# A change to a kernel

A Trainium2 kernel in raw Bass. Each change is traced through the code before it is run; then its result is given, and at the end why.

## The inputs

From the reference program:

~~~python
kernel_name = 'mk_gnn_resnorm_d1_gnn_r32_1c1727'
_drawn_inputs = setup_inputs
def setup_inputs(seed: int=0):
    np.random.seed(seed)
    _w = jnp.asarray
    def _rec_inputs():
        import jax
        import jax.numpy as jnp
        _gk = jax.random.key(seed)
        x = -0.001812 + 1 * jax.random.normal(jax.random.fold_in(_gk, 1), (3125, 32), jnp.float32)
        _s = jax.random.randint(jax.random.fold_in(_gk, 2), (25000,), 0, 3125, jnp.int32)
        _d = jax.random.randint(jax.random.fold_in(_gk, 3), (25000,), 0, 3125, jnp.int32)
        _loop = jnp.arange(3125, dtype=jnp.int32)
        src = jnp.concatenate([_s, _d, _loop])
        dst = jnp.concatenate([_d, _s, _loop])
        _o = jnp.argsort(dst, stable=True)
        src = src[_o]
        dst = dst[_o]
        edge_attr_10 = jax.random.uniform(jax.random.fold_in(_gk, 12), (53125, 10), jnp.float32, 0.0, 0.999998)
        edge_attr_3 = 0.00158508 + 0.999651 * jax.random.normal(jax.random.fold_in(_gk, 13), (53125, 3), jnp.float32)
        edge_weight = jax.random.uniform(jax.random.fold_in(_gk, 14), (53125,), jnp.float32, 0.0, 0.999997)
        return (x, src, dst, edge_attr_10, edge_attr_3, edge_weight)
    x, src, dst, edge_attr_10, edge_attr_3, edge_weight = _rec_inputs()
    def _L0_gnn_setup():
        import jax, jax.numpy as jnp
        import numpy as np
        SQRT3 = 3.0 ** 0.5
        def _mlp(emb, w1, w2):
            h = jax.nn.relu(emb @ w1 / jnp.sqrt(jnp.float32(w1.shape[0])))
            return h @ w2 / jnp.sqrt(jnp.float32(w2.shape[0]))
        key = jax.random.key(seed)
        ks = jax.random.split(key, 10)
        N, E = (10000, 5000)
        x = jax.random.normal(ks[0], (N, 32), jnp.float32)
        edge_src = jax.random.randint(ks[1], (E,), 0, N)
        edge_dst = jax.random.randint(ks[2], (E,), 0, N)
        edge_vec = jax.random.normal(ks[3], (E, 3), jnp.float32)
        emb = jax.random.uniform(ks[4], (E, 10), jnp.float32)
        norm = jax.random.uniform(ks[5], (E,), jnp.float32)
        fc1_w1 = jax.random.normal(ks[6], (10, 16), jnp.float32)
        fc1_w2 = jax.random.normal(ks[7], (16, 512), jnp.float32)
        fc2_w1 = jax.random.normal(ks[8], (10, 16), jnp.float32)
        fc2_w2 = jax.random.normal(ks[9], (16, 384), jnp.float32)
        return dict(x=x, edge_src=edge_src, edge_dst=edge_dst, edge_vec=edge_vec, emb=emb, norm=norm, num_nodes=N, fc1_w1=fc1_w1, fc1_w2=fc1_w2, fc2_w1=fc2_w1, fc2_w2=fc2_w2)
    _L0_gnn_all = _L0_gnn_setup()
    _L0_gnn_in = {k: v for k, v in _L0_gnn_all.items() if k in ('fc1_w1', 'fc1_w2', 'fc2_w1', 'fc2_w2')}
    del _L0_gnn_all
    return {'x': x, 'src': src, 'dst': dst, 'edge_attr_10': edge_attr_10, 'edge_attr_3': edge_attr_3, 'edge_weight': edge_weight, 'L0_gnn_fc1_w1': _L0_gnn_in['fc1_w1'], 'L0_gnn_fc1_w2': _L0_gnn_in['fc1_w2'], 'L0_gnn_fc2_w1': _L0_gnn_in['fc2_w1'], 'L0_gnn_fc2_w2': _L0_gnn_in['fc2_w2']}
def setup_inputs(seed=0):
    import zlib
    import numpy as np
    out = dict(_drawn_inputs(seed))
    spreads = {}
    factors = {}
    for name, (base, spread) in spreads.items():
        noise = np.random.default_rng([zlib.crc32(name.encode()), seed]).standard_normal(out[name].shape)
        drawn = base * np.exp(spread * noise) if base else spread * noise
        out[name] = jnp.asarray(drawn.astype(out[name].dtype))
    for name, factor in factors.items():
        out[name] = (out[name] * factor).astype(out[name].dtype)
    return out
~~~

## The kernel

This version passes the check below. Parts that the changes do not touch are left out, as marked.

~~~python
import math
from contextlib import ExitStack
import concourse.bass as bass
from concourse import mybir
F32 = mybir.dt.float32
BF16 = mybir.dt.bfloat16
I32 = mybir.dt.int32
ALU = mybir.AluOpType
ACT = mybir.ActivationFunctionType
AX = mybir.AxisListType
N = 3125
E = 53125
D = 32
TE = 128
T = 4
BE = TE * T
NB = -(-E // BE)
EP = NB * BE
TILES = NB * T
WIN = 42
PARTS = 3
OH = 10
P = 125
NT = N // P
OC = 40
HID = 10
SB = 12
SUPERS = -(-NB // SB)
CHUNK = 32 * NT
CA = 16
TA = CA * T
HALVES = ((0, 13), (13, NT))
SQRT3 = math.sqrt(3.0)
EPS = 1e-5
def program(nc, xp, xt, src_t, dst_t, base_t, bases_row, emb, vec_t, wgt, w1, w2a, w2b, out):
    ctx = ExitStack()
    with ctx:
        def sb(name, shape, dt=F32):
            return ctx.enter_context(nc.sbuf_tensor(name, shape, dt))
        def sem(name):
            return ctx.enter_context(nc.semaphore(name))
# ... lines 42 to 61 left out
        no_rows = sb("no_rows", [WIN, PARTS, D], BF16)
        src_i = sb("src_i", [128, TILES], I32)
        dst_i = sb("dst_i", [128, TILES], I32)
        dst_f = sb("dst_f", [128, TILES])
        base_i = sb("base_i", [128, NB], I32)
        base_f = sb("base_f", [128, NB])
        bases = sb("bases", [1, NB], I32)
        place = sb("place", [128, TILES], BF16)
        wgt_s = sb("wgt_s", [128, TILES])
        r4 = sb("r4", [128, TILES, 4])
        ext = sb("ext", [128, 1])
        misfits = sb("misfits", [1, 1], I32)
        e_dram = nc.dram_tensor("e_dram", (PARTS, NB * HID, BE), BF16, kind="Internal").ap()
        x_dram = nc.dram_tensor("x_dram", (PARTS, N + WIN, D), BF16, kind="Internal").ap()
        xs_r = [sb(f"xs{n}", [128, T, D]) for n in range(4)]
        window_r = [sb(f"window{n}", [WIN, PARTS, D], BF16) for n in range(3)]
        oh_r = [sb(f"oh{n}", [128, T, WIN], BF16) for n in range(OH)]
        oht_r = [sb(f"oht{n}", [WIN, BE], BF16) for n in range(2)]
        emb_r = [sb(f"emb{n}", [96, BE], BF16) for n in range(3)]
        e_in = sb("e_in", [SB * HID, BE])
        e_rest = sb("e_rest", [SB * HID, BE])
        e_part = sb("e_part", [SB * HID, PARTS, BE], BF16)
        fe_r = [sb(f"fe{n}", [128, T, 4, 32]) for n in range(2)]
        along_r = [sb(f"along{n}", [128, T, 3, 16]) for n in range(2)]
        f_r = [sb(f"f{n}", [128, BE]) for n in range(2)]
        h1_r = [sb(f"h1_{n}", [128, BE]) for n in range(2)]
        h2_r = [sb(f"h2_{n}", [128, BE]) for n in range(3)]
        p_s = sb("p_s", [128, 4, BE])
        z_s = sb("z_s", [128, 4, BE])
        u_r = [sb(f"u{n}", [128, BE]) for n in range(2)]
        v_s = sb("v_s", [128, BE], BF16)
        m1 = sb("m1", [128, T, 4, 16])
        m2 = sb("m2", [128, T, 2, 16])
        gsc = sb("gsc", [128, T, 16])
        m4 = sb("m4", [128, T, 3, 8])
        m5_r = [sb(f"m5_{n}", [128, T, 3, 8]) for n in range(2)]
        ohs_r = [sb(f"ohs{n}", [128, T, WIN]) for n in range(2)]
        acc = sb("acc", [128, 4 * CHUNK])
        eo_all = sb("eo_all", [128, NB, T, OC])
        late = eo_all[:].rearrange("p b t c -> p (b t c)")
        at = [20 * T * OC]
        def early(rows, size):
            first = at[0]
            at[0] += size
            assert at[0] <= NB * T * OC
            return late[0:rows, first:first + size]
        xt_s = early(P, NT * D).rearrange("p (m c) -> p m c", m=NT)
        x_rest = early(P, NT * D).rearrange("p (m c) -> p m c", m=NT)
        x_part = early(P, PARTS * NT * D // 2).bitcast(BF16).rearrange("p (n m c) -> p n m c", n=PARTS, m=NT)
        vt = early(128, 3 * TILES).rearrange("p (e k) -> p e k", k=3)
        n2_t = early(128, TILES)
        nrm_t = early(128, TILES)
        inv_t = early(128, TILES)
        tmp_t = early(128, TILES)
        place_f = early(128, TILES)
        bad = early(128, TILES)
        w1_s = early(96, 2 * 128).rearrange("p (n c) -> p n c", n=2)
        w1_mid = early(96, 128).bitcast(BF16).rearrange("p (n c) -> p n c", n=2)
        w2a_s = early(128, 2 * 128).rearrange("p (n c) -> p n c", n=2)
        xd = sb("xd", [128, T, D])
        dst_w = sb("dst_w", [128, T])
        eo_s = z_s[:, 0, 0:T * D].rearrange("p (t d) -> p t d", t=T)
        oh_w = z_s[:, 1:3, :].rearrange("p a e -> p (a e)")[:, 0:T * P].rearrange("p (t m) -> p t m", t=T)
        centre = sb("centre", [128, D])
        xt_n = sb("xt_n", [128, CHUNK])
        yn = sb("yn", [128, NT, D])
        sq = sb("sq", [128, NT, D])
        st = sb("st", [128, 6, NT])
        ps = ctx.enter_context(nc.psum_tensor("ps", [128, 8, 512], F32))
        f_ps = ps[:, 4, :]
        s2_ps = ps[:, 5, :]
        h1_ps = ps[:, 5, :]
        rows_ps = ps[:, 4, 0:T * D].rearrange("p (t d) -> p t d", t=T)
        h2_ps = ps[:, 6, :]
        v_ps = ps[:, 7, :]
        node_ps = ps[:, 6, 0:WIN]
        oht_ps = ps[0:WIN, 6, :].bitcast(BF16)[:, 0:BE]
        turned_ps = ps[:, 7, :]
        last_ps = ps[:, 0, :]
        src_loaded = sem("src_loaded")
        xt_loaded = sem("xt_loaded")
        vect_loaded = sem("vect_loaded")
        dst_loaded = sem("dst_loaded")
        bases_loaded = sem("bases_loaded")
        weights_loaded = sem("weights_loaded")
        wgt_loaded = sem("wgt_loaded")
        nodes_loaded = sem("nodes_loaded")
        pool_consts = sem("pool_consts")
        zeroed = sem("zeroed")
        acc_zeroed = sem("acc_zeroed")
        setup_step = sem("setup_step")
        consts_ready = sem("consts_ready")
        rep_step = sem("rep_step")
        misfit_parts = sem("misfit_parts")
        misfit_sum = sem("misfit_sum")
        misfits_ready = sem("misfits_ready")
        warm_set = sem("warm_set")
        n2_ready = sem("n2_ready")
        r4_step = sem("r4_step")
        norm_ready = sem("norm_ready")
        x_part_ready = sem("x_part_ready")
        x_rest_ready = sem("x_rest_ready")
        x_stored = sem("x_stored")
        weights_ready = sem("weights_ready")
        place_ready = sem("place_ready")
        r4_ready = sem("r4_ready")
        gathered = [sem(f"gathered{n}") for n in range(4)]
        rows_final = sem("rows_final")
        dst_gathered = sem("dst_gathered")
        window_loaded = [sem(f"window_loaded{n}") for n in range(3)]
        emb_loaded = [sem(f"emb_loaded{n}") for n in range(3)]
        e_loaded = sem("e_loaded")
        e_part_ready = sem("e_part_ready")
        e_rest_ready = sem("e_rest_ready")
        e_stored = sem("e_stored")
        emb_zeroed = sem("emb_zeroed")
        oh_made = sem("oh_made")
        oht_turned = sem("oht_turned")
        oht_copied = sem("oht_copied")
        rows_done = sem("rows_done")
        rows_copied = sem("rows_copied")
        fe_copied = sem("fe_copied")
        directed = sem("directed")
        along_done = sem("along_done")
        f_turned = sem("f_turned")
        f_copied = sem("f_copied")
        h1_done = sem("h1_done")
        h2_done = sem("h2_done")
        h1_ready = sem("h1_ready")
        h2_ready = sem("h2_ready")
        g_done = sem("g_done")
        p_done = sem("p_done")
        s1_step = sem("s1_step")
        v_step = sem("v_step")
        rep_done = sem("rep_done")
        z_done = sem("z_done")
        s2_done = sem("s2_done")
        u_ready = sem("u_ready")
        tr_done = sem("tr_done")
        fin_step = sem("fin_step")
        gsc_done = sem("gsc_done")
        tanh_done = sem("tanh_done")
        vec_step = sem("vec_step")
        e_free = sem("e_free")
        weighed = sem("weighed")
        eo_done = sem("eo_done")
        ohs_ready = sem("ohs_ready")
        node_done = sem("node_done")
        acc_done = sem("acc_done")
        fb_step = sem("fb_step")
        fb_turn = sem("fb_turn")
        fb_oh = sem("fb_oh")
        fb_mm = sem("fb_mm")
        sums_ready = sem("sums_ready")
        nodes_summed = sem("nodes_summed")
        nodes_turned = sem("nodes_turned")
        squared = sem("squared")
        ln_step = sem("ln_step")
        var_ready = sem("var_ready")
        std_ready = sem("std_ready")
        y_ready = sem("y_ready")
        stored = sem("stored")
        block = ctx.enter_context(nc.Block())
        def real(m):
            return 0 <= m < NB
        STEPS = range(-5, NB + 1)
        @block.sync
        def _(sp):
            def load_window(m):
                if m >= 3:
                    sp.wait_ge(rows_done, m - 2)
                base = sp.value_load(bases[0:1, m:m + 1], min_val=0, max_val=N - 1)
                sp.dma_start(window_r[m % 3][:], x_dram[:, bass.ds(base, WIN), :].rearrange("n m c -> m n c")
                             ).then_inc(window_loaded[m % 3], 16)
            def load_emb(m):
                sp.wait_ge(e_stored, 16 * (m // SB + 1))
                if m >= 3:
                    sp.wait_ge(h2_done, m - 2)
                for first in (0, 32, 64):
                    sp.dma_start(emb_r[m % 3][first:first + PARTS * HID], e_dram[:, m * HID:m * HID + HID, :]
                                 ).then_inc(emb_loaded[m % 3], 16)
            def load_super(q):
                rows = min(SB, NB - SB * q) * HID
                if q >= 1:
                    sp.wait_ge(e_part_ready, PARTS * q)
                sp.dma_start(e_in[0:rows], emb[SB * HID * q:SB * HID * q + rows, :]).then_inc(e_loaded, 16)
            def store_super(q):
                rows = min(SB, NB - SB * q) * HID
                sp.wait_ge(e_part_ready, PARTS * (q + 1))
                sp.dma_start(e_dram[:, SB * HID * q:SB * HID * q + rows, :].rearrange("n r e -> r n e"), e_part[0:rows]
                             ).then_inc(e_stored, 16)
            sp.dma_start(src_i[:, 0:TA], src_t[:, 0:TA]).then_inc(src_loaded, 16)
            sp.dma_start(xt_s, xp.rearrange("(p m) c -> p m c", p=P)).then_inc(xt_loaded, 16)
            load_super(0)
            sp.dma_start(bases[:], bases_row).then_inc(bases_loaded, 16)
            sp.dma_start(w1_s, w1).then_inc(weights_loaded, 16)
            sp.dma_start(w2a_s, w2a).then_inc(weights_loaded, 16)
            sp.dma_start(w_z[:].rearrange("p n c -> p (n c)"), w2b).then_inc(weights_loaded, 16)
            sp.wait_ge(zeroed, 1)
            sp.dma_start(x_dram[:, N:N + WIN, :].rearrange("n m c -> m n c"), no_rows[:]).then_inc(x_stored, 16)
            for n in range(PARTS):
                sp.wait_ge(x_part_ready, n + 1)
                sp.dma_start(x_dram[n, 0:N, :].rearrange("(p m) c -> p m c", p=P), x_part[:, n, :, :]).then_inc(x_stored, 16)
            sp.wait_ge(bases_loaded, 16)
            sp.wait_ge(x_stored, 64)
            load_window(0)
            load_window(1)
            sp.wait_ge(emb_zeroed, 3)
            load_window(2)
            load_emb(1)
            load_window(3)
            sp.dma_start(vt[:, TA:TILES, :], vec_t[:, TA:TILES, :]).then_inc(vect_loaded, 16)
            sp.dma_start(src_i[:, TA:TILES], src_t[:, TA:TILES]).then_inc(src_loaded, 16)
            load_emb(2)
            sp.dma_start(wgt_s[:], wgt).then_inc(wgt_loaded, 16)
            for i in STEPS:
                if i == 3:
                    sp.dma_start(xt_n[:], xt).then_inc(nodes_loaded, 16)
                if real(i + 5) and i + 5 >= 4:
                    load_window(i + 5)
                if i >= 1 and i % SB == 1 and i // SB + 1 < SUPERS:
                    load_super(i // SB + 1)
                if i >= 6 and i % SB == 6 and i // SB + 1 < SUPERS:
                    store_super(i // SB + 1)
                if real(i + 3) and i + 3 >= 3:
                    load_emb(i + 3)
            sp.wait_ge(y_ready, 1)
            first, end = HALVES[0]
            sp.dma_start(out.rearrange("(p m) d -> p m d", p=P)[:, first:end, :], yn[0:P, first:end, :]).then_inc(stored, 16)
            sp.wait_ge(stored, 32)
        @block.gpsimd
        def _(pool):
            def gather(m, first, end):
                n = m % 4
                if first == 0 and m >= 4:
                    pool.wait_ge(fe_copied, m - 3)
                if first == 0 and m == CA:
                    pool.wait_ge(src_loaded, 32)
                for t in range(first, end):
                    nc.gpsimd.indirect_dma_start(
                        xs_r[n][:, t, :], None, xp, bass.IndirectOffsetOnAxis(src_i[:, m * T + t:m * T + t + 1], axis=0)
                    ).then_inc(gathered[n], 16)
            def rows_at_destinations(m):
                if m >= 1:
                    pool.wait_ge(rows_final, m)
                for t in range(T):
                    nc.gpsimd.indirect_dma_start(
                        xd[:, t, :], None, xp, bass.IndirectOffsetOnAxis(dst_i[:, m * T + t:m * T + t + 1], axis=0)
                    ).then_inc(dst_gathered, 16)
                pool.wait_ge(dst_gathered, 16 * T * (m + 1))
                pool.wait_ge(rows_copied, m + 1)
                nc.gpsimd.tensor_copy(fe_r[m % 2][:, :, :, 8:16],
                                      xd[:].rearrange("p t (g u) -> p t g u", u=8)).then_inc(rows_final, 1)
            def rest_of_emb(q, n):
                rows = min(SB, NB - SB * q) * HID
                pool.wait_ge(e_part_ready, PARTS * q + n + 1)
                if n == 0:
                    nc.gpsimd.tensor_tensor(e_rest[0:rows], e_in[0:rows], e_part[0:rows, 0, :], ALU.subtract
                                            ).then_inc(e_rest_ready, 1)
                else:
                    nc.gpsimd.tensor_tensor(e_part[0:rows, 2, :], e_rest[0:rows], e_part[0:rows, 1, :], ALU.subtract
                                            ).then_inc(e_part_ready, 1)
            def later_emb(i):
                if i >= 3 and i % SB == 3 and i // SB + 1 < SUPERS:
                    rest_of_emb(i // SB + 1, 0)
                if i >= 4 and i % SB == 4 and i // SB + 1 < SUPERS:
                    rest_of_emb(i // SB + 1, 1)
            def directions(m):
                fe = fe_r[m % 2]
                r = r4[:, T * m:T * m + T, 1:4].unsqueeze(3).to_broadcast([128, T, 3, 16])
                pool.wait_ge(fe_copied, m + 1)
                pool.wait_ge(rows_copied, m + 1)
                pool.wait_ge(rows_final, m + 1)
                if m >= 2:
                    pool.wait_ge(along_done, m - 1)
                if m == CA:
                    pool.wait_ge(r4_ready, 2)
                nc.gpsimd.tensor_tensor(along_r[m % 2][:], fe[:, :, 1:4, 0:16], r, ALU.mult)
                nc.gpsimd.tensor_tensor(fe[:, :, 1:4, 16:32], fe[:, :, 0:1, 0:16].to_broadcast([128, T, 3, 16]), r,
                                        ALU.mult).then_inc(directed, 1)
# ... lines 342 to 373 left out
            with pool.Else():
                pool.sem_inc(rows_final, NB)
                for i in STEPS:
                    if i < 1:
# ... lines 378 to 387 left out
                        if i >= -1:
                            gather(i + 5, 0, T)
                    else:
                        if real(i + 5):
                            gather(i + 5, 0, 3)
# ... lines 393 to 398 left out
        def _(act):
            def tanhs(k):
                act.wait_ge(gsc_done, k + 1)
                nc.scalar.activation(eo_all[:, k, :, 0:16], gsc[:], ACT.Tanh).then_inc(tanh_done, 1)
            def copy_oht(m):
                act.wait_ge(oht_turned, m + 1)
                if m >= 2:
                    act.wait_ge(rows_done, m - 1)
                nc.scalar.copy(oht_r[m % 2][:], oht_ps).then_inc(oht_copied, 1)
            def copy_f(m):
                act.wait_ge(f_turned, m + 1)
                if m >= 2:
                    act.wait_ge(g_done, m - 1)
                nc.scalar.copy(f_r[m % 2][:], f_ps).then_inc(f_copied, 1)
            def copy_u(k):
                act.wait_ge(s2_done, k + 1)
                if k >= 2:
                    act.wait_ge(tr_done, k - 1)
                nc.scalar.copy(u_r[k % 2][:], s2_ps).then_inc(u_ready, 1)
            def copy_sources(m):
                act.wait_ge(gathered[m % 4], 16 * T * (m // 4 + 1))
                if m >= 2:
                    act.wait_ge(f_turned, m - 1)
                nc.scalar.copy(fe_r[m % 2][:, :, :, 0:8], xs_r[m % 4][:].rearrange("p t (g u) -> p t g u", u=8)
                               ).then_inc(fe_copied, 1)
            def copy_rows(m):
                act.wait_ge(rows_done, m + 1)
                if m >= 2:
                    act.wait_ge(f_turned, m - 1)
                nc.scalar.copy(fe_r[m % 2][:, :, :, 8:16], rows_ps.rearrange("p t (g u) -> p t g u", u=8)
                               ).then_inc(rows_copied, 1)
            def copy_one_hot(k):
                act.wait_ge(oh_made, k + 1)
                if k >= 2:
                    act.wait_ge(node_done, k - 1)
                nc.scalar.copy(ohs_r[k % 2][:], oh_r[k % OH][:]).then_inc(ohs_ready, 1)
            def part_of_v(m, n):
                act.wait_ge(s1_step, 3 * m + n + 1)
                nc.scalar.copy(v_s[:], v_ps).then_inc(v_step, 1)
            def hidden_1(m):
                act.wait_ge(h1_done, m + 1)
                if m >= 2:
                    act.wait_ge(p_done, m - 1)
                nc.scalar.activation(h1_r[m % 2][:], h1_ps, ACT.Relu, scale=1.0 / math.sqrt(10.0)).then_inc(h1_ready, 1)
            def hidden_2(m):
                act.wait_ge(h2_done, m + 1)
                if m >= 3:
                    act.wait_ge(z_done, m - 2)
                nc.scalar.activation(h2_r[m % 3][:], h2_ps, ACT.Relu, scale=1.0 / math.sqrt(10.0)).then_inc(h2_ready, 1)
            def part_of_emb(q, n):
                rows = min(SB, NB - SB * q) * HID
                if n == 0:
                    act.wait_ge(e_loaded, 16 * (q + 1))
                    if q >= 1:
                        act.wait_ge(e_stored, 16 * q)
                else:
                    act.wait_ge(e_rest_ready, q + 1)
                nc.scalar.copy(e_part[0:rows, n, :], (e_in if n == 0 else e_rest)[0:rows]).then_inc(e_part_ready, 1)
            def later_emb(i):
                if i >= 3 and i % SB == 3 and i // SB + 1 < SUPERS:
                    part_of_emb(i // SB + 1, 0)
                if i >= 4 and i % SB == 4 and i // SB + 1 < SUPERS:
                    part_of_emb(i // SB + 1, 1)
            act.dma_start(vt[:, 0:TA, :], vec_t[:, 0:TA, :]).then_inc(vect_loaded, 16)
            act.dma_start(dst_i[:], dst_t).then_inc(dst_loaded, 16)
            act.dma_start(base_i[:], base_t).then_inc(dst_loaded, 16)
            act.wait_ge(warm_set, 1)
            nc.scalar.activation(warmed[:], warm[:], ACT.Sqrt)
            act.wait_ge(n2_ready, 1)
            nc.scalar.activation(nrm_t[:, 0:TA], n2_t[:, 0:TA], ACT.Sqrt).then_inc(norm_ready, 1)
            for n in range(PARTS):
                if n == 0:
                    act.wait_ge(xt_loaded, 16)
                else:
                    act.wait_ge(x_rest_ready, n)
                nc.scalar.copy(x_part[:, n, :, :], xt_s if n == 0 else x_rest).then_inc(x_part_ready, 1)
                if n < 2:
                    part_of_emb(0, n)
            act.wait_ge(e_part_ready, PARTS)
            act.dma_start(e_dram[:, 0:SB * HID, :].rearrange("n r e -> r n e"), e_part[0:SB * HID]).then_inc(e_stored, 16)
            copy_oht(0)
            act.wait_ge(emb_zeroed, 1)
            act.wait_ge(e_stored, 16)
            for first in (0, 32, 64):
                act.dma_start(emb_r[0][first:first + PARTS * HID], e_dram[:, 0:HID, :]).then_inc(emb_loaded[0], 16)
            for i in STEPS:
                if real(i):
                    hidden_2(i)
                if real(i):
                    part_of_v(i, 0)
                if real(i + 1):
                    hidden_1(i + 1)
                if real(i):
                    part_of_v(i, 1)
                if real(i + 3) and i < 2:
                    copy_sources(i + 3)
                if real(i + 3):
                    copy_rows(i + 3)
                if real(i + 3) and i >= 2:
                    copy_sources(i + 3)
                if real(i + 4) and i + 4 >= 1:
                    copy_oht(i + 4)
                if real(i):
                    part_of_v(i, 2)
                if real(i - 3):
                    tanhs(i - 3)
                if real(i - 1):
                    copy_u(i - 1)
                if real(i + 2):
                    copy_f(i + 2)
                if real(i - 4):
                    copy_one_hot(i - 4)
                later_emb(i)
                if i == 2:
                    act.wait_ge(n2_ready, 2)
                    nc.scalar.activation(nrm_t[:, TA:TILES], n2_t[:, TA:TILES], ACT.Sqrt).then_inc(norm_ready, 1)
            copy_one_hot(NB - 3)
            tanhs(NB - 2)
            copy_one_hot(NB - 2)
            tanhs(NB - 1)
            copy_one_hot(NB - 1)
            nc.scalar.activation(warmed[:], warm[:], ACT.Sqrt)
            for n, (first, end) in enumerate(HALVES):
                act.wait_ge(nodes_turned, n + 1)
                nc.scalar.activation(sq[:, first:end, :], yn[:, first:end, :], ACT.Square).then_inc(squared, 1)
            act.wait_ge(var_ready, 1)
            nc.scalar.activation(st[:, 2, :], st[:, 1, :], ACT.Sqrt).then_inc(std_ready, 1)
            first, end = HALVES[1]
            act.wait_ge(y_ready, 2)
            act.dma_start(out.rearrange("(p m) d -> p m d", p=P)[:, first:end, :], yn[0:P, first:end, :]).then_inc(stored, 16)
        @block.vector
        def _(dve):
            setup = [0]
            def link(ins):
                setup[0] += 1
                ins.then_inc(setup_step, 1)
                dve.wait_ge(setup_step, setup[0])
            def one_hot(m):
                nc.vector.tensor_tensor(oh_r[m % OH][:], rank[:].unsqueeze(1).to_broadcast([128, T, WIN]),
                                        place[:, T * m:T * m + T].unsqueeze(2).to_broadcast([128, T, WIN]),
                                        ALU.is_equal).then_inc(oh_made, 1)
            def rest_of_x(n):
                dve.wait_ge(x_part_ready, n + 1)
                nc.vector.tensor_tensor(x_rest, xt_s if n == 0 else x_rest, x_part[:, n, :, :], ALU.subtract).then_inc(x_rest_ready, 1)
            def directions(step, first, end):
                part = slice(first, end)
                if step == 0:
                    dve.wait_ge(vect_loaded, 16 if first == 0 else 32)
                    return nc.vector.tensor_tensor(r4[:, part, 1:4], vt[:, part], vt[:, part], ALU.mult)
                if step == 1:
                    return nc.vector.tensor_reduce(n2_t[:, part], r4[:, part, 1:4], AX.X, ALU.add)
                if step == 2:
                    dve.wait_ge(norm_ready, 1 if first == 0 else 2)
                    return nc.vector.reciprocal(inv_t[:, part], nrm_t[:, part])
                if step == 3:
                    return nc.vector.tensor_tensor(tmp_t[:, part], n2_t[:, part], inv_t[:, part], ALU.mult)
                if step == 4:
                    return nc.vector.tensor_tensor(tmp_t[:, part], tmp_t[:, part], inv_t[:, part], ALU.mult)
                if step == 5:
                    return nc.vector.tensor_scalar(tmp_t[:, part], tmp_t[:, part], -0.5, 1.5, ALU.mult, ALU.add)
                if step == 6:
                    return nc.vector.tensor_tensor(inv_t[:, part], inv_t[:, part], tmp_t[:, part], ALU.mult)
                return nc.vector.tensor_tensor(r4[:, part, 1:4], vt[:, part],
                                               inv_t[:, part].unsqueeze(2).to_broadcast([128, end - first, 3]), ALU.mult)
            nc.vector.memset(warm[:], 1.0).then_inc(warm_set, 1)
            nc.vector.memset(r4[:, :, 0:1], 1.0).then_inc(setup_step, 1)
            setup[0] += 1
            dve.wait_ge(pool_consts, 5)
            link(nc.vector.tensor_copy(ident_h[:], ident[:]))
            link(nc.vector.tensor_copy(rank[:], rank_i[:]))
            nc.vector.memset(acc[:], 0.0).then_inc(acc_zeroed, 1)
            link(directions(0, 0, TA))
            directions(1, 0, TA).then_inc(n2_ready, 1)
            for step in range(2, 7):
                link(directions(step, 0, TA))
            directions(7, 0, TA).then_inc(r4_ready, 1)
            rest_of_x(0)
            dve.wait_ge(dst_loaded, 32)
            link(nc.vector.tensor_copy(dst_f[:], dst_i[:]))
            link(nc.vector.tensor_copy(base_f[:], base_i[:]))
            dve.wait_ge(x_rest_ready, 1)
            rest_of_x(1)
            link(nc.vector.tensor_tensor(place_f.rearrange("p (b t) -> p b t", t=T), dst_f[:].rearrange("p (b t) -> p b t", t=T),
                                         base_f[:].unsqueeze(2).to_broadcast([128, NB, T]), ALU.subtract))
            nc.vector.tensor_copy(place[:], place_f).then_inc(place_ready, 1)
            dve.wait_ge(place_ready, 1)
            one_hot(0)
            one_hot(1)
            one_hot(2)
            link(nc.vector.tensor_scalar(bad, place_f, float(WIN), None, ALU.is_ge))
            link(nc.vector.scalar_tensor_tensor(out=bad, in0=place_f, scalar=0.0, in1=bad, op0=ALU.is_lt, op1=ALU.add))
            nc.vector.tensor_reduce(ext[:], bad, AX.X, ALU.add).then_inc(misfit_parts, 1)
            c1, c2 = 0.25 / math.sqrt(32.0), 1.0 / 16.0
            dve.wait_ge(weights_loaded, 48)
            link(nc.vector.tensor_copy(w_first[:], w1_s))
            dve.wait_ge(misfit_sum, 1)
            nc.vector.tensor_copy(misfits[:], ps[0:1, 7, 0:1]).then_inc(misfits_ready, 1)
            link(nc.vector.tensor_tensor(w1_s, w1_s, w_first[:], ALU.subtract))
            link(nc.vector.tensor_copy(w1_mid, w1_s))
            nc.vector.tensor_copy(w_first[32:64], w1_mid[32:64]).then_inc(weights_ready, 1)
            nc.vector.tensor_tensor(w_first[64:96], w1_s[64:96], w1_mid[64:96], ALU.subtract).then_inc(weights_ready, 1)
            link(nc.vector.tensor_scalar(w_f[:], w2a_s[:, 1, :], c1 * SQRT3, None, ALU.mult))
            nc.vector.scalar_tensor_tensor(out=w_f[:], in0=w2a_s[:, 0, :], scalar=c1, in1=w_f[:], op0=ALU.mult,
                                           op1=ALU.add).then_inc(weights_ready, 1)
            one_hot(3)
            link(nc.vector.tensor_reduce(sel_w[:], ident[:].rearrange("p (j c) -> p c j", j=16), AX.X, ALU.add))
            link(nc.vector.memset(sum_m[:, 3:4, :], 0.0))
            nc.vector.tensor_copy(sum_m[:, 0:3, :], sel_w[:].unsqueeze(1).to_broadcast([128, 3, 8])).then_inc(consts_ready, 1)
            link(nc.vector.tensor_reduce(of_group[:], ident[:].rearrange("p (g c) -> p g c", g=4), AX.X, ALU.add))
            link(nc.vector.tensor_reduce(of_part[:], ident[:].rearrange("p (g n c) -> p n g c", g=4, n=4), AX.XY, ALU.add))
            nc.vector.tensor_scalar(less[1][:], ident[:], of_part[:, 2:3], -1.0, ALU.mult, ALU.mult).then_inc(rep_step, 1)
            link(nc.vector.tensor_tensor(of_part[:, 0:1], of_part[:, 0:1], of_part[:, 1:2], ALU.add))
            link(nc.vector.tensor_tensor(of_part[:, 1:2], of_part[:, 1:2], of_part[:, 2:3], ALU.add))
            link(nc.vector.tensor_tensor(of_part[:, 0:1], of_part[:, 0:1], of_part[:, 2:3], ALU.add))
# ... lines 613 to 616 left out
            def late_constants():
                link(nc.vector.tensor_scalar(w_z[:], w_z[:], c2, None, ALU.mult))
                nc.vector.tensor_scalar(w_z[:, 0, 16:24], w_z[:, 0, 16:24], SQRT3, None, ALU.mult).then_inc(weights_ready, 1)
                nc.vector.tensor_copy(iota[:], iota_i[:]).then_inc(consts_ready, 1)
                link(nc.vector.tensor_reduce(strip_sum[:], ident[:].rearrange("p (g c) -> p c g", g=4), AX.X, ALU.add))
                nc.vector.tensor_scalar(centre[:], strip_sum[:], -1.0 / D, None, ALU.add).then_inc(consts_ready, 1)
            def products(m):
                dve.wait_ge(g_done, m + 1)
                dve.wait_ge(h1_ready, m + 1)
                nc.vector.tensor_tensor(p_s[:], ps[:, 0:4, :], h1_r[m % 2][:].unsqueeze(1).to_broadcast([128, 4, BE]),
                                        ALU.mult).then_inc(p_done, 1)
            def base_of(k):
                if k == 0:
                    dve.wait_ge(bases_loaded, 16)
                return dve.value_load(bases[0:1, k:k + 1], min_val=0, max_val=N - 1)
            def accumulate(k, base):
                dve.wait_ge(node_done, k + 1)
                if k == 0:
                    dve.wait_ge(acc_zeroed, 1)
                nodes = acc[:, bass.ds(base, WIN)]
                nc.vector.tensor_tensor(nodes, nodes, node_ps, ALU.add).then_inc(acc_done, 1)
            def gated(k):
                gates = eo_all[:, k, :, 0:16]
                dve.wait_ge(tanh_done, k + 1)
                if k == 0:
                    dve.wait_ge(wgt_loaded, 16)
                nc.vector.tensor_tensor(gates, gates, wgt_s[:, T * k:T * k + T].unsqueeze(2).to_broadcast([128, T, 16]),
                                        ALU.mult).then_inc(weighed, 1)
            def outputs(k):
                dve.wait_ge(weighed, k + 1)
                nc.vector.tensor_tensor(eo_all[:, k, :, 16:OC].rearrange("p t (u k) -> p t k u", k=3), m5_r[k % 2][:],
                                        eo_all[:, k, :, 0:8].unsqueeze(2).to_broadcast([128, T, 3, 8]),
                                        ALU.mult).then_inc(eo_done, 1)
            def sum_along(m):
                dve.wait_ge(directed, m + 1)
                nc.vector.tensor_reduce(fe_r[m % 2][:, :, 0, 16:32], along_r[m % 2][:].rearrange("p t k u -> p t u k"), AX.X, ALU.add
                                        ).then_inc(along_done, 1)
            def products2(k):
                dve.wait_ge(rep_done, k + 1)
                dve.wait_ge(h2_ready, k + 1)
                nc.vector.tensor_tensor(z_s[:], ps[:, 0:4, :], h2_r[k % 3][:].unsqueeze(1).to_broadcast([128, 4, BE]),
                                        ALU.mult).then_inc(z_done, 1)
            def gates(k):
                dve.wait_ge(tr_done, k + 1)
                if k == 0:
                    dve.wait_ge(r4_ready, 1)
                if k == CA:
                    dve.wait_ge(r4_ready, 2)
                e_ps = (last_ps if k == NB - 1 else turned_ps).rearrange("p (t g c) -> p t g c", t=T, g=4)
                r = r4[:, T * k:T * k + T, 1:4].unsqueeze(3).to_broadcast([128, T, 3, 8])
                nc.vector.tensor_tensor(m4[:], e_ps[:, :, 0:1, 16:24].to_broadcast([128, T, 3, 8]), r,
                                        ALU.mult).then_inc(vec_step, 1)
                r = r4[:, T * k:T * k + T, :].unsqueeze(3).to_broadcast([128, T, 4, 16])
                nc.vector.tensor_tensor(m1[:], e_ps[:, :, :, 0:16], r, ALU.mult).then_inc(fin_step, 1)
                dve.wait_ge(vec_step, k + 1)
                nc.vector.tensor_tensor(m5_r[k % 2][:], m4[:], e_ps[:, :, 1:4, 16:24], ALU.add).then_inc(e_free, 1)
            def gate_sums(k):
                dve.wait_ge(fin_step, 2 * k + 1)
                nc.vector.tensor_tensor(m2[:], m1[:, :, 0:2, :], m1[:, :, 2:4, :], ALU.add).then_inc(fin_step, 1)
                dve.wait_ge(fin_step, 2 * k + 2)
                nc.vector.tensor_tensor(gsc[:], m2[:, :, 0, :], m2[:, :, 1, :], ALU.add).then_inc(gsc_done, 1)
            for i in STEPS:
                if real(i):
                    products(i)
                if real(i - 3):
                    gates(i - 3)
                if real(i - 1):
                    products2(i - 1)
                if real(i - 5):
                    base = base_of(i - 5)
                if real(i - 4):
                    gated(i - 4)
                if real(i - 5):
                    accumulate(i - 5, base)
                if real(i - 3):
                    gate_sums(i - 3)
                if real(i - 4):
                    outputs(i - 4)
                if real(i + 2):
                    sum_along(i + 2)
                if real(i + 5) and i + 5 >= 4:
                    one_hot(i + 5)
                if i == 0:
                    late_constants()
                for step, at_step in enumerate((0, 1, 3, 4, 5, 6, 7, 8)):
                    if i == at_step:
                        if step >= 1 and step != 2:
                            dve.wait_ge(r4_step, step if step < 2 else step - 1)
                        ins = directions(step, TA, TILES)
                        if step == 1:
                            ins.then_inc(n2_ready, 1)
                        elif step == 7:
                            ins.then_inc(r4_ready, 1)
                        else:
                            ins.then_inc(r4_step, 1)
            a, b, c, d = range(NB - 4, NB)
            gates(c)
            gated(b)
            gate_sums(c)
            outputs(b)
            gates(d)
            base = base_of(a)
            gated(c)
            gate_sums(d)
            outputs(c)
            accumulate(a, base)
            base = base_of(b)
            accumulate(b, base)
            flag = dve.value_load(misfits[0:1, 0:1], min_val=0, max_val=EP)
            gated(d)
            outputs(d)
            for k in (c, d):
                base = base_of(k)
                accumulate(k, base)
            with dve.If(flag):
                dve.wait_ge(acc_done, NB)
                nc.vector.memset(acc[:], 0.0).then_inc(fb_step, 1)
                dve.wait_ge(fb_step, 1)
                with dve.Fori(0, NB) as i:
                    nc.vector.tensor_copy(dst_w[:], dst_f[:, bass.ds(i * T, T)]).then_inc(fb_step, 1)
                    nc.vector.tensor_copy(eo_s, eo_all[:, bass.ds(i, 1), :, 8:OC].rearrange("p b t d -> p (b t) d")
                                          ).then_inc(fb_step, 1)
                    dve.wait_ge(fb_step, i * (2 + 2 * NT) + 3)
                    dve.sem_inc(fb_turn, 1)
                    with dve.Fori(0, NT) as m:
                        nc.vector.tensor_tensor(oh_w, iota[:].unsqueeze(1).to_broadcast([128, T, P]),
                                                dst_w[:].unsqueeze(2).to_broadcast([128, T, P]), ALU.is_equal).then_inc(fb_oh, 1)
                        dve.wait_ge(fb_oh, i * NT + m + 1)
                        nc.vector.tensor_scalar(dst_w[:], dst_w[:], -float(P), None, ALU.add).then_inc(fb_step, 1)
                        dve.wait_ge(fb_mm, i * NT + m + 1)
                        nodes = acc[0:D, bass.ds(m * P, P)]
                        nc.vector.tensor_tensor(nodes, nodes, ps[0:D, 0, 0:P], ALU.add).then_inc(fb_step, 1)
                        dve.wait_ge(fb_step, i * (2 + 2 * NT) + m * 2 + 5)
                nc.vector.engine_nop().then_inc(sums_ready, 1)
            with dve.Else():
                dve.wait_ge(acc_done, NB)
                nc.vector.engine_nop().then_inc(sums_ready, 1)
            turned = [0]
            def chain(ins):
                turned[0] += 1
                ins.then_inc(ln_step, 1)
                dve.wait_ge(ln_step, turned[0])
            dve.wait_ge(nodes_summed, 1)
            for first, end in HALVES:
                nc.vector.transpose(yn[:, first:end, :].rearrange("p m d -> p (m d)"),
                                    ps[:, 2:4, 0:CHUNK // 2].rearrange("p h (q m) -> p m h q", m=NT)[:, first:end]
                                    ).then_inc(nodes_turned, 1)
            for n, (first, end) in enumerate(HALVES):
                dve.wait_ge(squared, n + 1)
                ins = nc.vector.tensor_reduce(st[:, 5, first:end], sq[:, first:end, :], AX.X, ALU.add)
                if n == 0:
                    turned[0] += 1
                    ins.then_inc(ln_step, 1)
                else:
                    chain(ins)
            nc.vector.tensor_scalar(st[:, 1, :], st[:, 5, :], 1.0 / D, EPS, ALU.mult, ALU.add).then_inc(var_ready, 1)
# ... lines 773 to 783 left out
        def _(pe):
            def turn_one_hot(m):
                pe.wait_ge(oh_made, m + 1)
                if m >= 1:
                    pe.wait_ge(oht_copied, m)
                if m >= 4:
                    pe.wait_ge(h2_ready, m - 3)
                if m >= 9:
                    pe.wait_ge(acc_done, m - 8)
                for t in range(T):
                    last = nc.tensor.transpose(oht_ps[:, TE * t:TE * t + TE], oh_r[m % OH][:, t, :], ident_h[:])
                last.then_inc(oht_turned, 1)
            def turn_features(m):
                pe.wait_ge(along_done, m + 1)
                pe.wait_ge(rows_copied, min(m + 2, NB))
                for t in range(T):
                    last = nc.tensor.transpose(f_ps[:, TE * t:TE * t + TE],
                                               fe_r[m % 2][:, t].rearrange("p g c -> p (g c)"), ident[:])
                last.then_inc(f_turned, 1)
            def sum_1(m):
                pe.wait_ge(p_done, m + 1)
                if m == 0:
                    pe.wait_ge(consts_ready, 1)
                    pe.wait_ge(rep_step, 6)
                if m >= 3:
                    pe.wait_ge(e_free, m - 2)
                for g in range(4):
                    last = nc.tensor.matmul(v_ps[32 * g:32 * g + 32], sum_m[:].rearrange("p n c -> p (n c)"), p_s[:, g, :],
                                            start=True, stop=True)
                last.then_inc(s1_step, 1)
            def less_part(m, n):
                pe.wait_ge(v_step, 3 * m + n + 1)
                nc.tensor.matmul(v_ps, less[n][:], v_s[:], start=False, stop=True, skip_group_check=True).then_inc(s1_step, 1)
            def sum_2(k):
                pe.wait_ge(z_done, k + 1)
                if k == 0:
                    pe.wait_ge(weights_ready, 4)
                    pe.wait_ge(consts_ready, 3)
                pe.wait_ge(h1_ready, min(k + 3, NB))
                for g in range(4):
                    last = nc.tensor.matmul(s2_ps[32 * g:32 * g + 32], w_z[:, min(g, 1), :], z_s[:, g, :],
                                            start=True, stop=True)
                last.then_inc(s2_done, 1)
            def over_nodes(k):
                pe.wait_ge(eo_done, k + 1)
                if k + 6 > NB:
                    pe.wait_ge(ohs_ready, k + 1)
                    pe.wait_ge(acc_done, k)
                pe.wait_ge(h2_ready, min(k + 6, NB))
                for t in range(T):
                    last = nc.tensor.matmul(node_ps[32 * t:32 * t + 32], eo_all[:, k, t, 8:OC], ohs_r[k % 2][:, t, :],
                                            start=True, stop=True)
                last.then_inc(node_done, 1)
            def repeat(k):
                pe.wait_ge(p_done, min(k + 2, NB))
                pe.wait_ge(v_step, 3 * k + 3)
                for g in range(4):
                    last = nc.tensor.matmul(ps[:, g, :], rep_m[32 * g:32 * g + 32, g].rearrange("p j c -> p (j c)"), v_s[32 * g:32 * g + 32],
                                            start=True, stop=True)
                last.then_inc(rep_done, 1)
            def rows(m):
                pe.wait_ge(window_loaded[m % 3], 16 * (m // 3 + 1))
                pe.wait_ge(oht_copied, m + 1)
                if m == 1:
                    pe.wait_ge(rows_copied, 1)
                if m >= 2:
                    pe.wait_ge(f_copied, m - 1)
                for t in range(T):
                    for n in range(PARTS):
                        last = nc.tensor.matmul(rows_ps[:, t, :], oht_r[m % 2][:, TE * t:TE * t + TE],
                                                window_r[m % 3][:, n, :], start=(n == 0), stop=(n == PARTS - 1))
                last.then_inc(rows_done, 1)
            def turn(k):
                pe.wait_ge(u_ready, k + 1)
                bank = 0 if k == NB - 1 else 7
                if k < NB - 1:
                    pe.wait_ge(v_step, 3 * min(k + 3, NB))
                if 1 <= k < NB - 1:
                    pe.wait_ge(e_free, k)
                for t in range(T):
                    last = nc.tensor.transpose(ps[:, bank, TE * t:TE * t + TE], u_r[k % 2][:, TE * t:TE * t + TE], ident[:])
                last.then_inc(tr_done, 1)
            def hidden_1(m):
                pe.wait_ge(emb_loaded[m % 3], 48 * (m // 3 + 1))
                if m >= 3:
                    pe.wait_ge(u_ready, m - 2)
                nc.tensor.matmul(h1_ps, w_first[:, 0, :], emb_r[m % 3][:], start=True, stop=True).then_inc(h1_done, 1)
            def hidden_2(m):
                pe.wait_ge(oht_copied, min(m + 4, NB))
                if m + 3 >= NB:
                    pe.wait_ge(acc_done, m - 5)
                nc.tensor.matmul(h2_ps, w_first[:, 1, :], emb_r[m % 3][:], start=True, stop=True).then_inc(h2_done, 1)
            def first_layer(m):
                pe.wait_ge(f_copied, m + 1)
                if m >= 2:
                    pe.wait_ge(z_done, m - 1)
                for g in range(4):
                    last = nc.tensor.matmul(ps[:, g, :], w_f[32 * g:32 * g + 32], f_r[m % 2][32 * g:32 * g + 32],
                                            start=True, stop=True)
                last.then_inc(g_done, 1)
            def misfits_of_all():
                pe.wait_ge(pool_consts, 5)
                pe.wait_ge(misfit_parts, 1)
                nc.tensor.matmul(ps[0:1, 7, 0:1], ext[:], ones[:], start=True, stop=True).then_inc(misfit_sum, 1)
            def keep_warm(n):
                for _ in range(n):
                    nc.tensor.matmul(ps[:, 1, 0:128], ident[:], ident[:], start=True, stop=True)
            def nodes_themselves():
                pe.wait_ge(nodes_loaded, 16)
                for h in range(2):
                    for g in range(4):
                        nc.tensor.matmul(ps[32 * g:32 * g + 32, 2 + h, 0:CHUNK // 2], centre[32 * g:32 * g + 32],
                                         xt_n[32 * g:32 * g + 32, h * CHUNK // 2:(h + 1) * CHUNK // 2], start=True, stop=False)
# ... lines 897 to 958 left out
def kernel(x, src, dst, edge_attr_10, edge_attr_3, edge_weight,
# ... lines 960 to 964 left out
    def padded(a, fill):
        a = np.asarray(a)
        tail = np.empty((EP - E,) + a.shape[1:], a.dtype)
        tail[:] = fill
        return np.concatenate([a, tail])
    def by_tile(a):
        return a.reshape((TILES, TE) + a.shape[1:]).swapaxes(0, 1)
    x, src, dst = (np.asarray(a) for a in (x, src, dst))
    w11, w12, w21, w22 = (np.asarray(a) for a in (L0_gnn_fc1_w1, L0_gnn_fc1_w2, L0_gnn_fc2_w1, L0_gnn_fc2_w2))
# ... lines 974 to 979 left out
    w1[:, 0:PARTS * HID, 0] = np.tile(np.repeat(w11, 8, axis=1), (PARTS, 1))
    w1[:, 0:PARTS * HID, 1] = np.tile(np.repeat(w21, 8, axis=1), (PARTS, 1))
# ... lines 982 to 987 left out
    w2b = np.zeros((128, 2, 4, 8), w22.dtype)
    for n, kind in enumerate((2, 0, 4)):
        w2b[:, 0, n], w2b[:, 1, n] = second[kind], second[kind + 1]
    xt = np.zeros((4 * CHUNK, D), x.dtype)
    xt[0:N] = x
    given = {"xp": xp, "xt": xt.reshape(4, CHUNK, D).swapaxes(1, 2).reshape(128, CHUNK), "src_t": by_tile(src_p), "dst_t": by_tile(dst_p),
             "base_t": np.repeat(base[None], 128, axis=0), "bases_row": base[None],
             "emb": padded(edge_attr_10, 0.0).reshape(NB, BE, HID).swapaxes(1, 2).reshape(NB * HID, BE), "vec_t": by_tile(vec_p), "wgt": by_tile(wgt_p),
             "w1": w1.reshape(96, 2, 128), "w2a": w2a.reshape(128, 2, 128), "w2b": w2b.reshape(128, 64)}
    arrays, args = {}, {}
    for name, a in given.items():
        a = np.ascontiguousarray(a)
        arrays[f"in_{name}"] = a
        args[name] = nc.dram_tensor(f"in_{name}", a.shape, mybir.dt.from_np(a.dtype), kind="ExternalInput").ap()
    args["out"] = nc.dram_tensor("out_y", (N, D), F32, kind="ExternalOutput").ap()
# ... lines 1003 to 1006 left out
~~~

## The check

Each version is built for the chip and then run in the instruction-level simulator with its race detector on. The run must end, and the outputs must be finite and agree with the reference within bounds. A version can fail by a data race, a semaphore race, a deadlock, NaN or inf, wrong values, a read of memory that it has not written, or a refusal by the build. The simulator fills memory that was never written with NaN and refuses most reads of bytes that still belong to an earlier tile.

## Change 1, to the kernel above

~~~diff
--- before.py
+++ after.py
@@ -141,6 +141,7 @@
         src_loaded = sem("src_loaded")
         xt_loaded = sem("xt_loaded")
         vect_loaded = sem("vect_loaded")
+        vect_rest_loaded = sem("vect_rest_loaded")
         dst_loaded = sem("dst_loaded")
         bases_loaded = sem("bases_loaded")
         weights_loaded = sem("weights_loaded")
@@ -257,6 +258,7 @@
             sp.dma_start(w1_s, w1).then_inc(weights_loaded, 16)
             sp.dma_start(w2a_s, w2a).then_inc(weights_loaded, 16)
             sp.dma_start(w_z[:].rearrange("p n c -> p (n c)"), w2b).then_inc(weights_loaded, 16)
+            sp.dma_start(vt[:, TA:TILES, :], vec_t[:, TA:TILES, :]).then_inc(vect_rest_loaded, 16)
             sp.wait_ge(zeroed, 1)
             sp.dma_start(x_dram[:, N:N + WIN, :].rearrange("n m c -> m n c"), no_rows[:]).then_inc(x_stored, 16)
             for n in range(PARTS):
@@ -270,7 +272,6 @@
             load_window(2)
             load_emb(1)
             load_window(3)
-            sp.dma_start(vt[:, TA:TILES, :], vec_t[:, TA:TILES, :]).then_inc(vect_loaded, 16)
             sp.dma_start(src_i[:, TA:TILES], src_t[:, TA:TILES]).then_inc(src_loaded, 16)
             load_emb(2)
             sp.dma_start(wgt_s[:], wgt).then_inc(wgt_loaded, 16)
@@ -490,6 +491,9 @@
                     hidden_1(i + 1)
                 if real(i):
                     part_of_v(i, 1)
+                if i == -1:
+                    act.wait_ge(n2_ready, 2)
+                    nc.scalar.activation(nrm_t[:, TA:TILES], n2_t[:, TA:TILES], ACT.Sqrt).then_inc(norm_ready, 1)
                 if real(i + 3) and i < 2:
                     copy_sources(i + 3)
                 if real(i + 3):
@@ -509,9 +513,6 @@
                 if real(i - 4):
                     copy_one_hot(i - 4)
                 later_emb(i)
-                if i == 2:
-                    act.wait_ge(n2_ready, 2)
-                    nc.scalar.activation(nrm_t[:, TA:TILES], n2_t[:, TA:TILES], ACT.Sqrt).then_inc(norm_ready, 1)
             copy_one_hot(NB - 3)
             tanhs(NB - 2)
             copy_one_hot(NB - 2)
@@ -543,7 +544,7 @@
             def directions(step, first, end):
                 part = slice(first, end)
                 if step == 0:
-                    dve.wait_ge(vect_loaded, 16 if first == 0 else 32)
+                    dve.wait_ge(vect_loaded if first == 0 else vect_rest_loaded, 16)
                     return nc.vector.tensor_tensor(r4[:, part, 1:4], vt[:, part], vt[:, part], ALU.mult)
                 if step == 1:
                     return nc.vector.tensor_reduce(n2_t[:, part], r4[:, part, 1:4], AX.X, ALU.add)
@@ -698,7 +699,7 @@
                     one_hot(i + 5)
                 if i == 0:
                     late_constants()
-                for step, at_step in enumerate((0, 1, 3, 4, 5, 6, 7, 8)):
+                for step, at_step in enumerate((-2, -2, 0, 0, 0, 1, 1, 1)):
                     if i == at_step:
                         if step >= 1 and step != 2:
                             dve.wait_ge(r4_step, step if step < 2 else step - 1)
~~~

### Trace

1. Hunks.
 - A new semaphore `vect_rest_loaded`.
 - SP: the load of `vt[:, TA:TILES, :]` moves ahead of `sp.wait_ge(zeroed, 1)` and increments the new semaphore.
 - SP: the old load after `load_window(3)` goes, and with it the second 16 on `vect_loaded`.
 - ACT: the Sqrt of `nrm_t[:, TA:TILES]`, with its wait `n2_ready` 2 and increment of `norm_ready`, is added at i = -1, between `part_of_v(i, 1)` and `copy_sources`.
 - ACT: the same block at i = 2, after `later_emb`, goes.
 - DVE: step 0 of `directions` waits `vect_rest_loaded` 16 for the second part.
 - DVE: the eight steps run at i = (-2, -2, 0, 0, 0, 1, 1, 1) instead of (0, 1, 3, ..., 8).

2. New semaphore. `vect_loaded` now gets 16 only, from ACT's `vt[:, 0:TA, :]`; its printed waiter asks 16. Each load has its own count, so neither wait can be met by the other's partial increments. The Trainium skill's DMA page says only the full 16 means that the data landed, and both waits ask that. Formerly 32 meant both loads; now 16 on the second covers exactly columns 64 to 415 (TA = 64, NB = 104, TILES = 416), which is what step 0 reads. No printed line asks for `vect_loaded` 32. The total of semaphores is about a hundred, below the 256 on the core, of which some are reserved.

3. Moved load. Does anything earlier own those bytes? `vt` is an `early` slice of `eo_all` from block 20 on. `early` advances `at[0]`, so `xt_s`, `x_part`, `n2_t` and the weights are disjoint from it. The first tenant in blocks 20 and up is `tanhs(20)`, at i = 23, long after this load. The DMA has no wait ahead of it, so nothing can block it; the later SP DMAs use other bytes.

4. DVE counts. `r4_step` is incremented by steps 0, 2, 3, 4, 5, 6.
 - i = -2: step 0 makes it 1. Step 1 waits 1, then `n2_ready` becomes 2.
 - i = 0: step 2 waits `norm_ready` 2 and makes it 2. Step 3 waits 2, makes 3. Step 4 waits 3, makes 4.
 - i = 1: step 5 waits 4, makes 5. Step 6 waits 5, makes 6. Step 7 waits 6, then `r4_ready` becomes 2.

 The skill's VectorE page warns that the drain does not make a same-engine read-after-write safe. Steps now sit back to back, and each has its wait: `tmp_t` and `inv_t` go through steps 2 to 7 each behind the previous count. Step 3 reads `n2_t` from step 1; `norm_ready` 2 stands behind it, since ACT waited for `n2_ready` 2. Step 7 overwrites the squares that step 1 read, behind the same chain. Every link is covered.

5. Could the ACT wait at i = -1 deadlock? It precedes `copy_sources(2)`, `copy_rows(2)`, `copy_oht(3)` and `copy_f(1)`. DVE must finish step 1 at i = -2 without any of them. Before it in that trip DVE runs `sum_along(0)`, which needs `directed` 1 from Pool, whose loop is partly left out. ACT's trip i = -2 ends with `copy_f(0)`, waiting `f_turned` 1, and PE's `turn_features(0)` waits `along_done` 1. So ACT reaches i = -1 only after `sum_along(0)` is done. After it DVE at i = -2 has no `one_hot` (i + 5 = 3), and goes straight to step 0, whose only wait is the unblocked load. The unseen Pool order cannot matter here.

6. Could DVE's `norm_ready` 2 at i = 0 block ACT? The Sqrt is in ACT's trip -1, after `hidden_1(0)`, which DVE's `products(0)` needs. ACT's Sqrt needs only DVE's trip -2. There is no cycle. `late_constants` precedes steps 2 to 4 and writes `w_z`, `iota`, `strip_sum` and `centre` only.

7. Disjointness with readers. Pool's `directions(m)` and DVE's `gates(k)` read `r4` columns 4m to 4m+3. Through m = 15 these stay below column 64; both wait `r4_ready` 2 at 16. Step 0's intermediate squares at columns 64 and up are thus never read by them. ACT writes `nrm_t[:, 64:416]`, apart from the first part.

8. Operands. The Sqrt and vector forms are unchanged SBUF forms with starts at partition 0. Sqrt between Relu and Copy costs a table switch; the skill's ScalarE page says a load is placed before each activation that needs one.

9. Weighing. No fault was found. The riskiest access is ACT's early read of `n2_t[:, TA:TILES]` with its blocking wait; it is closed by `act.wait_ge(n2_ready, 2)` together with `copy_f(0)` having already waited past `sum_along(0)`. The forecast is a pass, with a small remainder for left-out lines.

Verdict before the run: it passes the check (chance of passing: 95 in 100).

### Result

The version passed the check. It also gave the right result on a Trainium2 chip.

## Why change 1 passed

A near version failed with a semaphore race:

~~~text
SemaphoreRace: SP (I-59) increments semaphore 102:vect_loaded from 16 to 32 and is not ordered after DVE (I-11263)'s wait for it >= 16, which can be met by Activation (I-7866) (incremented it to 16) and also by this update: on hardware the wait may pass after either.
~~~

From that version to this one:

~~~diff
--- before.py
+++ after.py
@@ -142,4 +142,5 @@
         xt_loaded = sem("xt_loaded")
         vect_loaded = sem("vect_loaded")
+        vect_rest_loaded = sem("vect_rest_loaded")
         dst_loaded = sem("dst_loaded")
         bases_loaded = sem("bases_loaded")
@@ -258,5 +259,5 @@
             sp.dma_start(w2a_s, w2a).then_inc(weights_loaded, 16)
             sp.dma_start(w_z[:].rearrange("p n c -> p (n c)"), w2b).then_inc(weights_loaded, 16)
-            sp.dma_start(vt[:, TA:TILES, :], vec_t[:, TA:TILES, :]).then_inc(vect_loaded, 16)
+            sp.dma_start(vt[:, TA:TILES, :], vec_t[:, TA:TILES, :]).then_inc(vect_rest_loaded, 16)
             sp.wait_ge(zeroed, 1)
             sp.dma_start(x_dram[:, N:N + WIN, :].rearrange("n m c -> m n c"), no_rows[:]).then_inc(x_stored, 16)
@@ -491,4 +492,7 @@
                 if real(i):
                     part_of_v(i, 1)
+                if i == -1:
+                    act.wait_ge(n2_ready, 2)
+                    nc.scalar.activation(nrm_t[:, TA:TILES], n2_t[:, TA:TILES], ACT.Sqrt).then_inc(norm_ready, 1)
                 if real(i + 3) and i < 2:
                     copy_sources(i + 3)
@@ -510,7 +514,4 @@
                     copy_one_hot(i - 4)
                 later_emb(i)
-                if i == -2:
-                    act.wait_ge(n2_ready, 2)
-                    nc.scalar.activation(nrm_t[:, TA:TILES], n2_t[:, TA:TILES], ACT.Sqrt).then_inc(norm_ready, 1)
             copy_one_hot(NB - 3)
             tanhs(NB - 2)
@@ -544,5 +545,5 @@
                 part = slice(first, end)
                 if step == 0:
-                    dve.wait_ge(vect_loaded, 16 if first == 0 else 32)
+                    dve.wait_ge(vect_loaded if first == 0 else vect_rest_loaded, 16)
                     return nc.vector.tensor_tensor(r4[:, part, 1:4], vt[:, part], vt[:, part], ALU.mult)
                 if step == 1:
~~~

The place that could most easily have broken is the second `vt` load, moved ahead of `sp.wait_ge(zeroed, 1)`. Nothing DVE does precedes it there, so it may finish before or after ACT's load of `vt[:, 0:TA, :]`.

The line that keeps this right is `dve.wait_ge(vect_loaded if first == 0 else vect_rest_loaded, 16)`. `vect_loaded` now has one increment of 16, and the other load's 16 goes to `vect_rest_loaded`.

The near version kept the early load on `vect_loaded`. Its message names SP's step from 16 to 32, not ordered after DVE's wait for 16, which either load could meet. DVE could then square columns 0 to 63 before they had landed. The rule comes from the message; the skill's DMA page supports it by advising one semaphore per in-flight slot.

The kernel before the change shared the semaphore, but its SP load came after `sp.wait_ge(x_part_ready, n + 1)`. For n = 1 that needs `x_rest_ready` 1 from `rest_of_x(0)`, which DVE runs after its wait for 16.

The early arithmetic holds too: `r4_step` waits chain the steps, and ACT's wait for `n2_ready` 2 at i = -1 follows `copy_f(0)`, hence `sum_along(0)`.

The trace in hindsight. The forecast was right. Step 2 decided it: each load has its own count, so neither can meet the other's wait. It did not say why the shared count had been safe before the move. One remark in step 8 is false: it says that the Sqrt between Relu and Copy costs a table switch. Relu and Copy are in every table set, ACT's activations before it are Sqrt, Copy and Relu, and its first Tanh comes at i = 3, so no switch is due at i = -1. That remark bears on time only; Recounted: TILES is 416, TA is 64, `r4_step` reaches 6 before step 7, and `tanhs(20)` comes at i = 23. Step 5 met left-out Pool and PE loops, but closed through printed waits: `copy_f(0)` needs `f_turned`, which needs `along_done`. The clean run settles the small doubt in step 9 about those lines for the simulator, and the chip run gave the right result as well.

To carry over. When a DMA load is moved earlier and its semaphore counts another load too, check whether the moved increment is still ordered after an earlier wait on that semaphore, or after the increments that this wait counts; if neither, give each load its own semaphore or let the wait ask for the total of both.
